# A change to a kernel

A Trainium2 kernel in raw Bass. Each change is traced through the code before it is run; then its result is given, and at the end why.

## The kernel

This version passes the check below. Parts that the changes do not touch are left out, as marked.

~~~python
from contextlib import ExitStack
import numpy as np
import concourse.bass as bass
from concourse import mybir
ALU = mybir.AluOpType
ACT = mybir.ActivationFunctionType
AX = mybir.AxisListType
F32 = mybir.dt.float32
BF16 = mybir.dt.bfloat16
I32 = mybir.dt.int32
I16 = mybir.dt.int16
B, CH, T = 16, 64, 256
H, D = 8, 8
HID = 1024
P = 128
TILES = B // 2
UNITS = 2 * H
KC = T // P
EPS = 1e-5
SCORE_SCALE = 1.0 / float(np.sqrt(np.float32(D)))
Q_TERMS = (0, 0, 0, 1, 1, 2)
K_TERMS = (0, 1, 2, 0, 1, 0)
# ... lines 23 to 28 stand in the diff
E4M3_MAGIC = 1.5 * 2.0 ** 20
E4M3_MIN_NORMAL = 2.0 ** -6
# ... lines 31 to 33 left out
def rope_tables():
    theta = (1.0 / np.float32(10000.0) ** (np.arange(0, D // 2, 2, dtype=np.float32) / np.float32(D // 2)))
# ... lines 36 to 44 left out
def flamingo_layer(nc, x, ctx, g_xattn, g_ffn, w_heads, b_heads, wo_bv, w_gating, w_linear, cos_sin, ident, out):
# ... lines 46 to 48 left out
    parts_dram = nc.dram_tensor("parts_dram", (2, 2, P, TERMS, T), BF16, kind="Internal").ap()
    max_dram = nc.dram_tensor("max_dram", (2, 2, 2, UNITS, P), BF16, kind="Internal").ap()
    with ExitStack() as stack:
        def sb(name, shape, dt):
            return stack.enter_context(nc.sbuf_tensor(name, shape, dt))
        def sem(name):
            return stack.enter_context(nc.semaphore(name))
        x_sb = sb("x_sb", [P, TILES * T], F32)
# ... lines 57 to 60 left out
        w_out = sb("w_out", [P, CH + 1], F32)
        w_o, bv_sb = w_out[:, 0:CH], w_out[:, CH:CH + 1]
        rope_sb = sb("rope_sb", [P, 2, T], F32)
        ident_f = sb("ident_f", [P, P], F32)
        ident_b = sb("ident_b", [P, P], BF16)
        b_proj = sb("b_proj", [P, 5], F32)
        gates = sb("gates", [P, 2], F32)
# ... lines 68 to 73 stand in the diff
        norm1 = [sb(f"norm1_{n}", [P, TILES], F32) for n in range(4)]
        stats2 = sb("stats2", [P, 6], F32)
        moments2 = sb("moments2", [P, 2], F32)
        norm2 = [sb(f"norm2_{n}", [P, 1], F32) for n in range(4)]
# ... lines 78 to 83 left out
        parts = sb("parts", [P, 3, 2 * T], BF16)
        q_exp = [sb(f"q_exp{p}", [P, UNITS * T], BF16) for p in range(2)]
# ... lines 86 to 95 stand in the diff
        xn2_pow = sb("xn2_pow", [P, T], F32)
        xn2_sum = sb("xn2_sum", [P, T], F32)
        xn_b = sb("xn_b", [P, TILES * T], BF16)
        xn_t = sb("xn_t", [P, 2, KC, HALF], BF16)
        w_stage = sb("w_stage", [P, 2 * HID], F32)
        w_pow = sb("w_pow", [P, 2 * HID], F32)
        w_sum = sb("w_sum", [P, 2 * HID], F32)
# ... lines 103 to 114 stand in the diff
        max_ps = [bank(f"max_ps{n}") for n in range(2)]
        pv_ps = [bank(f"pv_ps{n}") for n in range(2)]
# ... lines 117 to 123 stand in the diff
        x_loaded = sem("x_loaded")
        w_loaded = sem("w_loaded")
        consts_loaded = sem("consts_loaded")
        g_loaded = sem("g_loaded")
        wts_loaded = sem("wts_loaded")
        wts_pow = sem("wts_pow")
        wts_sum = sem("wts_sum")
        wts_ready = sem("wts_ready")
        zeroed_v = sem("zeroed_v")
        zeroed_p = sem("zeroed_p")
        gates_ready = sem("gates_ready")
# ... lines 135 to 143 left out
        v_ready = sem("v_ready")
# ... lines 145 to 152 left out
        expanded = [sem(f"expanded{s}") for s in range(2)]
# ... lines 154 to 159 stand in the diff
        scores_done = sem("scores_done")
        exp_done = sem("exp_done")
        pv_done = sem("pv_done")
        ot_ready = sem("ot_ready")
        inv_ready = sem("inv_ready")
        scaled = sem("scaled")
        onorm_ready = sem("onorm_ready")
        wo_done = sem("wo_done")
        y_ready = sem("y_ready")
        x1_ready = sem("x1_ready")
        ln2 = sem("ln2")
        xn2_ready = sem("xn2_ready")
# ... lines 172 to 175 left out
        up_done = sem("up_done")
        gelu_ready = sem("gelu_ready")
        act_ready = sem("act_ready")
        act8_ready = sem("act8_ready")
        down_done = sem("down_done")
        ffnb_ready = sem("ffnb_ready")
        out_ready = sem("out_ready")
        out_stored = sem("out_stored")
        W_DMAS = 5
        CONST_DMAS = 5
# ... lines 186 to 192 stand in the diff
            eng.wait_ge(s, count)
        def cols(i, n):
            return bass.ds(i * n, n)
# ... lines 196 to 205 left out
        def is_step(k, *steps):
            return isinstance(k, int) and k in steps
        def rsqrt_start(eng, s, count, moments, norm):
            value, half, y, _ = norm
            eng.tensor_scalar(value, moments, EPS, None, ALU.add).then_inc(s, 1)
            eng.tensor_scalar(half, moments, EPS, -0.5, ALU.add, ALU.mult).then_inc(s, 1)
            eng.wait_ge(s, count + 1)
            eng.tensor_scalar(y.bitcast(I32), value.bitcast(I32), 1, None, ALU.logical_shift_right).then_inc(s, 1)
            eng.wait_ge(s, count + 3)
            eng.tensor_scalar(y.bitcast(I32), y.bitcast(I32), -1.0, float(0x5F3759DF), ALU.mult, ALU.add).then_inc(s, 1)
        def rsqrt_newton(eng, s, count, norm):
            _, half, y, work = norm
            eng.wait_ge(s, count)
            if y.shape[1] == 1:
                eng.scalar_tensor_tensor(work, y, y, half, ALU.mult, ALU.mult).then_inc(s, 1)
                eng.wait_ge(s, count + 1)
            else:
                eng.tensor_tensor(work, y, y, ALU.mult).then_inc(s, 1)
                eng.wait_ge(s, count + 1)
                count += 1
                eng.tensor_tensor(work, work, half, ALU.mult).then_inc(s, 1)
                eng.wait_ge(s, count + 1)
            eng.scalar_tensor_tensor(y, work, 1.5, y, ALU.add, ALU.mult).then_inc(s, 1)
        block = stack.enter_context(nc.Block())
        @block.sync
        def _(sp):
            def load_tiles(dst, src, first, last, loaded):
                for s in range(2):
                    sp.dma_start(dst[64 * s:64 * s + 64, first * T:last * T].rearrange("c (i t) -> c i t", t=T),
                                 src[s][:, first:last, :]).then_inc(loaded, 16)
            load_tiles(x_sb, x_tiles, 0, 1, x0_loaded)
# ... lines 237 to 250 stand in the diff
            def send_out(i, p):
                part_sems = (part0_ready, part1_ready, part2_ready)
                for part, (first, count) in enumerate(((0, 3), (3, 2), (5, 1))):
                    sp.wait_ge(part_sems[part], i + 1)
                    src = parts[:, part:part + 1, 0:T].broadcast_to((P, count, T))
                    sp.dma_start(parts_dram[p, 0][:, first:first + count, :], src).then_inc(parts_stored, 16)
                for first, count in ((0, 3), (3, 2), (5, 1)):
# ... lines 258 to 284 left out
            run_steps(sp, step)
            for i in range(TILES):
                sp.wait_ge(out_ready, i + 1)
                for s in range(2):
                    sp.dma_start(out_tiles[s][:, i, :], x_sb[64 * s:64 * s + 64, i * T:(i + 1) * T]).then_inc(
                        out_stored, 16)
# ... lines 291 to 296 stand in the diff
            pool.wait_ge(zeroed_p, 3)
            nc.gpsimd.memset(k_exp[1][MAX_ROW:MAX_ROW + 2, :].bitcast(F32), BF16_ONES).then_inc(zeroed_p, 1)
            def load_weights(n):
                wait(pool, wts_sum, n)
                if n < 2:
                    src = w_gating[n].rearrange("(c p) f -> p c f", p=P)
                    stage = w_stage[:].rearrange("p (c f) -> p c f", c=KC)
                else:
                    src = w_linear.rearrange("(f p) t -> p f t", p=P)
                    stage = w_stage[:].rearrange("p (f t) -> p f t", t=T)
                pool.dma_start(stage, src).then_inc(wts_loaded, 16)
            def add_weights(n):
                pool.wait_ge(wts_pow, 2 * n + 2)
                wait(pool, wts_ready, n)
                nc.gpsimd.tensor_tensor(w_sum[:], w_stage[:], w_pow[:], ALU.add).then_inc(wts_sum, 1)
            def round_weights(n):
                pool.wait_ge(wts_sum, n + 1)
                nc.gpsimd.tensor_tensor((w_gate8, w_up8, w_down8)[n][:], w_sum[:], w_pow[:],
                                        ALU.subtract).then_inc(wts_ready, 1)
            def split_parts(i):
                pool.wait_ge(qk_ready, i + 1)
                pool.wait_ge(part0_ready, i + 1)
                wait(pool, part2_ready, i)
                wait(pool, part1_ready, i)
                nc.gpsimd.tensor_tensor(left1[:], qk[:], parts[:, 0, :], ALU.subtract).then_inc(left_ready, 1)
                pool.wait_ge(left_ready, i + 1)
# ... lines 323 to 336 stand in the diff
                wait(pool, left_ready, i)
                wait(pool, part0_ready, i)
# ... lines 339 to 344 stand in the diff
                                        ALU.add).then_inc(x1_ready, 1)
            def round_second(i):
                pool.wait_ge(xn2_ready, 3 * i + 3)
                wait(pool, xnb_ready, i)
                nc.gpsimd.tensor_tensor(xn2_sum[:], xn2[:], xn2_pow[:], ALU.add).then_inc(xn2_summed, 1)
                pool.wait_ge(xn2_summed, i + 1)
                nc.gpsimd.tensor_tensor(xn_b[:, cols(i, T)], xn2_sum[:], xn2_pow[:],
                                        ALU.subtract).then_inc(xnb_ready, 1)
            load_weights(0)
            pool.wait_ge(zeroed_p, 4)
            pool.wait_ge(w_loaded, 16 * W_DMAS)
# ... lines 356 to 387 stand in the diff
            w_blocks = w_proj[:].rearrange("c (n d) -> c n d", d=P)
            for s in range(2):
                act.dma_start(w_blocks[64 * s:64 * s + 64, :, 64 * s:64 * s + 64], w_heads).then_inc(w_loaded, 16)
# ... lines 391 to 406 stand in the diff
                    gates_ready, 1)
                act.wait_ge(gates_ready, 2)
                nc.scalar.activation(gated_bo[:], out_bias[:], ACT.Copy, scale=tanh_g[:, 0:1]).then_inc(
                    gates_ready, 1)
            def take_rope(i, direct):
                src, dst = (misc_b, rope_a) if direct else (misc_a, rope_b)
# ... lines 413 to 430 left out
            def take_part1(i):
                act.wait_ge(left_ready, i + 1)
                nc.scalar.copy(parts[:, 1, :], left1[:]).then_inc(part1_ready, 1)
            def take_y(i):
                act.wait_ge(wo_done, i + 1)
                wait(act, x1_ready, i)
                if is_step(i, 0):
# ... lines 438 to 443 stand in the diff
                nc.scalar.copy(xn_t[:, first // 4, :, at], turned_rows(bank)[:, :, at]).then_inc(xt_ready, 1)
            def step(k, par, project, split, maxima, exps, finish):
                for u in range(UNITS):
                    if exps:
                        act.wait_ge(scores_done, UNITS * k + u + 1)
# ... lines 449 to 454 stand in the diff
                        take_part1(k + 2)
                    if u == 5 and is_step(k, -2):
                        take_bias()
                    if u == 6 and maxima:
# ... lines 459 to 506 stand in the diff
                    nc.vector.bn_stats(stats[:, i, :], x_sb[:, i * T:(i + 1) * T]).then_inc(ln1, 1)
                for n, i in enumerate(tiles):
                    dve.wait_ge(ln1, base + n + 1)
                    nc.vector.bn_aggr(moments[:, i, :], stats[:, i, :]).then_inc(ln1, 1)
                dve.wait_ge(ln1, base + 2 * count)
                norm = [n[:, first:first + count] for n in norm1]
# ... lines 513 to 516 left out
                base += 2 * count + 4 + steps * NEWTON_STEPS
                dve.wait_ge(ln1, base)
                for i in tiles:
                    nc.vector.tensor_scalar(xn_sb[:, i * T:(i + 1) * T], x_sb[:, i * T:(i + 1) * T],
                                            moments[:, i, 0:1], norm1[2][:, i:i + 1], ALU.subtract,
                                            ALU.mult).then_inc(xn_ready, 1)
# ... lines 523 to 528 stand in the diff
                nc.vector.memset(v_ext[p][:], 0.0).then_inc(zeroed_v, 1)
            dve.wait_ge(zeroed_v, 6)
            for p in range(2):
                pairs = v_ext[p][:].rearrange("p (n b) r -> p n b r", b=2)
                for hl in range(2):
# ... lines 534 to 587 stand in the diff
                nc.vector.tensor_scalar(w_pow[:].bitcast(I32), w_stage[:].bitcast(I32), F32_EXPONENT, None,
                                        ALU.bitwise_and).then_inc(wts_pow, 1)
                dve.wait_ge(wts_pow, 2 * n + 1)
                nc.vector.tensor_scalar(w_pow[:], w_pow[:], E4M3_MAGIC, E4M3_MAGIC * E4M3_MIN_NORMAL, ALU.mult,
                                        ALU.max).then_inc(wts_pow, 1)
            def step(k, par, project, split, maxima, exps, finish):
                for u in range(UNITS):
                    if maxima:
                        i = k + 1
# ... lines 597 to 668 stand in the diff
            def project_bias():
                pe.wait_ge(consts_loaded, 16 * CONST_DMAS)
                pe.wait_ge(zeroed_v, 11)
                pe.wait_ge(rope_done, 4)
                for s in range(2):
                    mm = nc.tensor.matmul(misc_b[64 * s:64 * s + 64, 0:1], w_o, bv_sb, start=True, stop=True)
# ... lines 675 to 697 left out
            def scores(i, p, u):
                wait(pe, exp_done, UNITS * i + u - 1)
                at = (u // H * H + HEAD_ORDER[u % H]) * T
                for c in range(KC):
                    mm = nc.tensor.matmul(exp_ps[u % 2][:, c * T:(c + 1) * T], k_exp[p][:, at + c * P:at + (c + 1) * P],
                                          q_exp[p][:, at:at + T], start=True, stop=True)
                mm.then_inc(scores_done, 1)
            def weigh(i, p, n):
                s, hl = n // 2, n % 2
# ... lines 707 to 727 stand in the diff
                mm.then_inc(wo_done, 1)
            def turn_rows(bank, first, count):
                pe.wait_ge(xnb_ready, first + count)
                for c in range(KC):
                    for i in range(first, first + count):
                        mm = nc.tensor.transpose(turned_rows(bank)[:, c, i % 4 * P:(i % 4 + 1) * P],
                                                 xn_b[:, i * T + c * P:i * T + (c + 1) * P], ident_b[:])
                mm.then_inc(xt_done, 1)
            def step(k, par, project, split, maxima, exps, finish):
                def capped(i, by):
                    return by * (min(i, TILES - 1) + 1) if isinstance(i, int) else by * (i + 1)
                if is_step(k, -2):
                    project_bias()
                for u in range(UNITS):
                    if maxima:
                        if u % H == 0:
                            pe.wait_ge(expanded[u // H], EXPANDED * (k + 2))
                        maximum_scores(k + 1, 1 - par, u)
                    if exps:
                        if u % H == 0:
                            pe.wait_ge(max_loaded[u // H], 16 * (k + 1))
# ... lines 749 to 794 stand in the diff
            pe.wait_ge(wts_ready, 2)
            pe.wait_ge(xt_ready, 1)
# ... lines 797 to 824 stand in the diff
    from concourse.bass_utils import run_bass_kernel_spmd
# ... lines 826 to 831 left out
    heads = (L0_xattn_Wq, np.asarray(L0_xattn_Wq)[partner], L0_xattn_Wk, np.asarray(L0_xattn_Wk)[partner], L0_xattn_Wv)
# ... lines 833 to 848 left out
~~~

## The check

Each version is built for the chip and then run in the instruction-level simulator with its race detector on. The run must end, and the outputs must be finite and agree with the reference within bounds. A version can fail by a data race, a semaphore race, a deadlock, NaN or inf, wrong values, a read of memory that it has not written, or a refusal by the build. The simulator fills memory that was never written with NaN and refuses most reads of bytes that still belong to an earlier tile. The race detector takes semaphore waits and drains, with what follows from them, as order. Queue order serves between TensorE's matmuls and transposes, except in the row-tile case below; on another engine it does not order a compute instruction's write after an earlier compute instruction's read, whatever the distance. It also counts as data races, when nothing orders them, two engines on one PSUM bank and 32-partition quadrant, reads included; two matmuls from different row tiles of one tiling mode into one bank and quadrant; and two Pool instructions in which different Q7 cores both read or both write the same 16 partitions, the cores being counted from each operand's start partition. A wait on an engine's compute instruction covers its earlier compute instructions. Most reads of SBUF or PSUM bytes last written under another tensor's name are refused, padding included.

## Change 1, to the kernel above

~~~diff
--- before.py
+++ after.py
@@ -23,6 +23,7 @@
 TERMS = len(Q_TERMS)
 MAX_ROW = 64
 F_CH = HID // P
+PAIRS = F_CH // 2
 ROWS = TILES * P
 HALF = ROWS // 2
 HEAD_ORDER = (0, 2, 4, 6, 1, 3, 5, 7)
@@ -68,6 +69,7 @@
         tanh_g = sb("tanh_g", [P, 2], F32)
         out_bias = sb("out_bias", [P, 1], F32)
         gated_bo = sb("gated_bo", [P, 1], F32)
+        one_and_half = sb("one_and_half", [P, 1], F32)
         zero_rows = sb("zero_rows", [2, H * T], BF16)
         stats = sb("stats", [P, TILES, 6], F32)
         moments = sb("moments", [P, TILES, 2], F32)
@@ -86,10 +88,11 @@
         k_exp = [sb(f"k_exp{p}", [P, UNITS * T], BF16) for p in range(2)]
         v_ext = [sb(f"v_ext{p}", [P, KC * 2 * H, 32], F32) for p in range(2)]
         max_cols = sb("max_cols", [P, 2, UNITS], F32)
-        max_rows = sb("max_rows", [UNITS, 2, 2, P], BF16)
+        max_parts = sb("max_parts", [P, 2, 2, UNITS], BF16)
+        max_rows = sb("max_rows", [2 * UNITS, 2, P], BF16)
         probs = sb("probs", [P, 8, KC * T], F32)
         o_t = sb("o_t", [P, 2, T], F32)
-        inv_sum = sb("inv_sum", [P, 2, 16], F32)
+        inv_sum = sb("inv_sum", [P, 2 * T // 32, 2], F32)
         o_norm = sb("o_norm", [P, 2, T], F32)
         attn_y = sb("attn_y", [P, T], F32)
         xn2 = sb("xn2", [P, T], F32)
@@ -103,12 +106,13 @@
         w_gate8 = sb("w_gate8", [P, KC * HID], BF16)
         w_up8 = sb("w_up8", [P, KC * HID], BF16)
         w_down8 = sb("w_down8", [P, F_CH * T], BF16)
-        gelu_b = sb("gelu_b", [P, 2, HALF], BF16)
-        act_b = sb("act_b", [P, 2, HALF], BF16)
-        act_pow = sb("act_pow", [P, 2, HALF], BF16)
-        act_sum = sb("act_sum", [P, 2, HALF], F32)
-        act8 = sb("act8", [P, F_CH * ROWS], BF16)
-        ffn_b = sb("ffn_b", [P, TILES // 2, T], BF16)
+        gelu_b = sb("gelu_b", [P, 2, 2 * HALF], BF16)
+        up_b = sb("up_b", [P, 2, 2 * HALF], BF16)
+        act_b = sb("act_b", [P, 2, 2 * HALF], BF16)
+        act_pow = sb("act_pow", [P, 2, 2 * HALF], BF16)
+        act_sum = sb("act_sum", [P, 2, 2 * HALF], F32)
+        act8 = sb("act8", [P, 2 * F_CH * HALF], BF16)
+        ffn_b = sb("ffn_b", [P, TILES * T], BF16)
         def bank(name):
             return stack.enter_context(nc.psum_tensor(name, [P, 512], F32))
         exp_ps = [bank(f"exp_ps{n}") for n in range(2)]
@@ -117,7 +121,10 @@
         misc_a = bank("misc_a")
         misc_b = bank("misc_b")
         ffn_ps = (max_ps, exp_ps)
+        turned_max = misc_a[0:2 * UNITS, 0:P // 2].bitcast(BF16)
         last_ps = (pv_ps[1], misc_b, exp_ps[0], exp_ps[1])
+        def pair(buffer, slot):
+            return buffer[:, slot]
         def turned_rows(bank):
             return bank[:].bitcast(BF16).rearrange("p (c r) -> p c r", c=KC)
         x0_loaded = sem("x0_loaded")
@@ -154,6 +161,7 @@
         max_done = sem("max_done")
         reduced = sem("reduced")
         maxt_done = sem("maxt_done")
+        maxpart_ready = sem("maxpart_ready")
         maxrow_ready = sem("maxrow_ready")
         max_stored = [sem(f"max_stored{s}") for s in range(2)]
         max_loaded = [sem(f"max_loaded{s}") for s in range(2)]
@@ -186,7 +194,7 @@
         PARTS_STORED = 6 * 16
         EXPANDED = 3 * 16
         NEWTON_STEPS = 3
-        LN_STEPS = 6 + 2 * NEWTON_STEPS
+        LN_STEPS = 6 + 4 * NEWTON_STEPS
         def wait(eng, s, count):
             if isinstance(count, int) and count <= 0:
                 return
@@ -237,14 +245,20 @@
             load_tiles(ctx_sb, ctx_tiles, 0, 1, ctx0_loaded)
             load_tiles(x_sb, x_tiles, 1, TILES, x_loaded)
             load_tiles(ctx_sb, ctx_tiles, 1, TILES, ctx_loaded)
+            for n, g in enumerate((g_xattn, g_ffn)):
+                sp.dma_start(gates[:, n:n + 1], g.broadcast_to((P, 1))).then_inc(g_loaded, 16)
+            sp.wait_ge(zeroed_v, 2)
+            for g in range(4):
+                sp.dma_start(w_out[32 * g:32 * g + 16, :], wo_bv[16 * g:16 * g + 16, :]).then_inc(consts_loaded, 16)
+            sp.dma_start(ident_f[:], ident).then_inc(consts_loaded, 16)
             def fetch_ctx(i, p):
                 wait(sp, v_done, i - 1)
                 for s in range(2):
                     src = ctx_tiles[s][:, bass.ds(i, 1), :].rearrange("c i t -> c (i t)")
                     sp.dma_start(ctx_v[p][64 * s:64 * s + 64, :], src).then_inc(ctx_v_loaded[p], 16)
             def max_trip(i, p, s):
-                sp.wait_ge(maxrow_ready, 4 * i + 2 * s + 2)
-                sp.dma_start(max_dram[p, s].rearrange("j u q -> u j q"), max_rows[:, s]).then_inc(max_stored[s], 16)
+                sp.wait_ge(maxrow_ready, 2 * i + s + 1)
+                sp.dma_start(max_dram[p, s].rearrange("j u q -> (j u) q"), max_rows[:, s]).then_inc(max_stored[s], 16)
                 sp.wait_ge(max_stored[s], 16 * (i + 1))
                 sp.dma_start(q_exp[p][MAX_ROW:MAX_ROW + 2, s * H * T:(s + 1) * H * T],
                              max_dram[p, s].rearrange("j u q -> j (u q)")).then_inc(max_loaded[s], 16)
@@ -291,6 +305,7 @@
             sp.wait_ge(out_stored, 16 * 2 * TILES)
         @block.gpsimd
         def _(pool):
+            nc.gpsimd.memset(one_and_half[:], 1.5)
             nc.gpsimd.memset(zero_rows[:], 0.0).then_inc(zeroed_p, 1)
             nc.gpsimd.memset(q_exp[1][:].bitcast(F32), 0.0).then_inc(zeroed_p, 1)
             nc.gpsimd.memset(k_exp[1][:].bitcast(F32), 0.0).then_inc(zeroed_p, 1)
@@ -323,14 +338,15 @@
                 pool.wait_ge(part1_ready, i + 1)
                 nc.gpsimd.tensor_tensor(parts[:, 2, :], left1[:], parts[:, 1, :],
                                         ALU.subtract).then_inc(part2_ready, 1)
-            def rotate(i):
-                def of_both(t):
-                    return t.rearrange("p (n t) -> p n t", n=2)
-                table = [rope_sb[:, n:n + 1, :].broadcast_to((P, 2, T)) for n in range(2)]
+            def of_both(t):
+                return t.rearrange("p (n t) -> p n t", n=2)
+            table = [rope_sb[:, n:n + 1, :].broadcast_to((P, 2, T)) for n in range(2)]
+            def rotate_by_cos(i):
                 pool.wait_ge(rope_done, 4 * i + 2)
                 wait(pool, qk_ready, i)
                 nc.gpsimd.tensor_tensor(of_both(by_cos[:]), of_both(rope_a[:]), table[0],
                                         ALU.mult).then_inc(cos_done, 1)
+            def rotate_by_sin(i):
                 pool.wait_ge(rope_done, 4 * i + 4)
                 nc.gpsimd.tensor_tensor(of_both(by_sin[:]), of_both(rope_b[:]), table[1],
                                         ALU.mult).then_inc(sin_done, 1)
@@ -339,6 +355,19 @@
                 pool.wait_ge(cos_done, i + 1)
                 pool.wait_ge(sin_done, i + 1)
                 nc.gpsimd.tensor_tensor(qk[:], by_cos[:], by_sin[:], ALU.add).then_inc(qk_ready, 1)
+            norm2_ap = [n[:] for n in norm2]
+            def second_newton(i):
+                _, half, y, work = norm2_ap
+                for n in range(NEWTON_STEPS):
+                    base = LN_STEPS * i + 6 + 4 * n
+                    pool.wait_ge(ln2, base)
+                    nc.gpsimd.tensor_tensor(work, y, y, ALU.mult).then_inc(ln2, 1)
+                    pool.wait_ge(ln2, base + 1)
+                    nc.gpsimd.tensor_tensor(work, work, half, ALU.mult).then_inc(ln2, 1)
+                    pool.wait_ge(ln2, base + 2)
+                    nc.gpsimd.tensor_tensor(work, work, one_and_half[:], ALU.add).then_inc(ln2, 1)
+                    pool.wait_ge(ln2, base + 3)
+                    nc.gpsimd.tensor_tensor(y, work, y, ALU.mult).then_inc(ln2, 1)
             def residual(i):
                 pool.wait_ge(y_ready, i + 1)
                 nc.gpsimd.tensor_tensor(x_sb[:, cols(i, T)], x_sb[:, cols(i, T)], attn_y[:],
@@ -356,32 +385,39 @@
             def step(k, par, project, split, maxima, exps, finish):
                 if split:
                     split_parts(k + 2)
-                if is_step(k, -2, -1, 0):
-                    add_weights(k + 2)
-                    if k < 0:
-                        load_weights(k + 3)
                 if finish:
                     residual(k - 1)
-                if project:
-                    rotate(k + 3)
-                if finish:
+                    if project:
+                        rotate_by_cos(k + 3)
+                    second_newton(k - 1)
+                    if project:
+                        rotate_by_sin(k + 3)
                     round_second(k - 1)
-                if is_step(k, -2, -1, 0):
-                    round_weights(k + 2)
+                elif project:
+                    rotate_by_cos(k + 3)
+                    rotate_by_sin(k + 3)
+                for n, (add_in, round_in) in enumerate(((-2, -1), (TILES - 3, TILES - 3), (TILES - 1, TILES - 1))):
+                    if is_step(k, add_in):
+                        add_weights(n)
+                        if n < 2:
+                            load_weights(n + 1)
+                    if is_step(k, round_in):
+                        round_weights(n)
             run_steps(pool, step)
             residual(TILES - 1)
-            def round_hidden(j, f, half, slot):
-                pool.wait_ge(act_ready, 4 * j + 4)
-                at = bass.ds(f * ROWS + half * HALF, HALF)
-                nc.gpsimd.tensor_tensor(act8[:, at], act_sum[:, slot, :], act_pow[:, slot, :],
-                                        ALU.subtract).then_inc(act8_ready, 1)
-            for f in range(F_CH):
-                round_hidden(f, f, 0, f % 2)
-                if f == 3:
+            def round_hidden(m, slot):
+                pool.wait_ge(act_ready, 4 * m + 4)
+                nc.gpsimd.tensor_tensor(act8[:, bass.ds(m * 2 * HALF, 2 * HALF)], pair(act_sum, slot),
+                                        pair(act_pow, slot), ALU.subtract).then_inc(act8_ready, 1)
+            for m in range(PAIRS):
+                if m == 0:
+                    second_newton(TILES - 1)
+                if m == 1:
                     round_second(TILES - 1)
-            with pool.Fori(0, F_CH // 2, 1) as t:
-                for n in range(2):
-                    round_hidden(F_CH + 2 * t + n, 2 * t + n, 1, n)
+                round_hidden(m, m % 2)
+            with pool.Fori(PAIRS, 2 * PAIRS - 1, 2) as m:
+                round_hidden(m, 0)
+                round_hidden(m + 1, 1)
         @block.scalar
         def _(act):
             act.wait_ge(zeroed_v, 1)
@@ -391,16 +427,10 @@
             for s in range(2):
                 act.dma_start(b_proj[64 * s:64 * s + 64, :], b_heads).then_inc(w_loaded, 16)
             act.dma_start(rope_sb[:], cos_sin).then_inc(w_loaded, 16)
-            for n, g in enumerate((g_xattn, g_ffn)):
-                act.dma_start(gates[:, n:n + 1], g.broadcast_to((P, 1))).then_inc(g_loaded, 16)
-            act.wait_ge(zeroed_v, 2)
-            for g in range(4):
-                act.dma_start(w_out[32 * g:32 * g + 16, :], wo_bv[16 * g:16 * g + 16, :]).then_inc(consts_loaded, 16)
-            act.dma_start(ident_f[:], ident).then_inc(consts_loaded, 16)
-            act.wait_ge(g_loaded, 32)
-            nc.scalar.activation(tanh_g[:], gates[:], ACT.Tanh).then_inc(gates_ready, 1)
             act.wait_ge(w_loaded, 16 * W_DMAS)
             def take_bias():
+                act.wait_ge(g_loaded, 32)
+                nc.scalar.activation(tanh_g[:], gates[:], ACT.Tanh).then_inc(gates_ready, 1)
                 act.wait_ge(gates_ready, 1)
                 act.wait_ge(bias_done, 1)
                 nc.scalar.activation(out_bias[:], misc_b[:, 0:1], ACT.Identity, bias=b_proj[:, 4:5]).then_inc(
@@ -438,6 +468,10 @@
                     act.wait_ge(gates_ready, 3)
                 nc.scalar.activation(attn_y[:], misc_a[:, 0:T], ACT.Identity, bias=gated_bo[:],
                                      scale=tanh_g[:, 0:1]).then_inc(y_ready, 1)
+            def take_max(i, s):
+                act.wait_ge(maxt_done, 2 * i + s + 1)
+                wait(act, max_stored[s], 16 * i)
+                nc.scalar.copy(max_rows[:, s], turned_max).then_inc(maxrow_ready, 1)
             def take_turned(n, bank, first, count):
                 act.wait_ge(xt_done, n + 1)
                 at = slice(first % 4 * P, (first % 4 + count) * P)
@@ -449,6 +483,8 @@
                         wait(act, pv_done, 4 * k + u // 4 - 1)
                         nc.scalar.activation(probs[:, u % 8, :], exp_ps[u % 2][:], ACT.Exp,
                                              scale=SCORE_SCALE).then_inc(exp_done, 1)
+                    if u == 2 and exps:
+                        take_max(k, 1)
                     if u == 1 and split:
                         take_part0(k + 2)
                     if u == 4 and split:
@@ -459,48 +495,45 @@
                         take_v(k + 1, 1 - par)
                     if u == 7 and finish:
                         take_y(k - 1)
-                    if u == 11 and project:
+                    if u == 9 and project:
                         take_rope(k + 3, True)
+                    if u == 10 and maxima:
+                        take_max(k + 1, 0)
                     if u == 13 and project:
                         take_rope(k + 3, False)
                     if u == 12 and is_step(k, TILES - 2):
                         take_turned(0, misc_b, 0, 4)
             run_steps(act, step)
-            def gelu(j, slot):
+            def gelu(j, slot, chunk):
                 act.wait_ge(up_done, j + 1)
-                nc.scalar.activation(gelu_b[:, slot, :], ffn_ps[slot][0][:],
-                                     ACT.Gelu_apprx_tanh).then_inc(gelu_ready, 1)
-            def take_down(i, bank, slot):
+                at = slice(chunk * HALF, (chunk + 1) * HALF)
+                nc.scalar.activation(gelu_b[:, slot, at], ffn_ps[chunk][0][:], ACT.Gelu_apprx_tanh).then_inc(
+                    gelu_ready, 1)
+                nc.scalar.copy(up_b[:, slot, at], ffn_ps[chunk][1][:]).then_inc(gelu_ready, 1)
+            def take_down(i, bank):
                 act.wait_ge(down_done, i + 1)
-                nc.scalar.copy(ffn_b[:, slot, :], bank[:, 0:T]).then_inc(ffnb_ready, 1)
-            for f in range(F_CH):
-                gelu(f, f % 2)
-                if f == 1:
+                nc.scalar.copy(ffn_b[:, cols(i, T)], bank[:, 0:T]).then_inc(ffnb_ready, 1)
+            def gelu_pair(m, slot):
+                wait(act, act_ready, 4 * (m - 2) + 1)
+                for chunk in range(2):
+                    gelu(2 * m + chunk, slot, chunk)
+            for m in range(PAIRS):
+                gelu_pair(m, m % 2)
+                if m == 0:
                     take_y(TILES - 1)
-                if f == 3:
+                if m == 1:
                     take_turned(1, misc_b, TILES // 2, TILES // 2 - 1)
             take_turned(2, misc_a, TILES - 1, 1)
-            def second_half(t, first):
-                for n in range(2):
-                    gelu(F_CH + 2 * t + n, n)
-                if not first:
-                    act.wait_ge(out_ready, t)
-                take_down(t, pv_ps[0], 0)
-            second_half(0, True)
-            with act.Fori(1, F_CH // 2, 1) as t:
-                second_half(t, False)
+            with act.Fori(PAIRS, 2 * PAIRS - 1, 2) as m:
+                for slot in range(2):
+                    gelu_pair(m + slot, slot)
+                    take_down(m + slot - PAIRS, pv_ps[0])
             for n in range(TILES // 2):
-                if n == 0:
-                    act.wait_ge(out_ready, TILES // 2)
-                take_down(TILES // 2 + n, last_ps[n], n)
+                take_down(TILES // 2 + n, last_ps[n])
         @block.vector
         def _(dve):
             nc.vector.memset(w_proj[:], 0.0).then_inc(zeroed_v, 1)
             nc.vector.memset(w_out[:], 0.0).then_inc(zeroed_v, 1)
-            nc.vector.memset(q_exp[0][:].bitcast(F32), 0.0)
-            nc.vector.memset(k_exp[0][:].bitcast(F32), 0.0).then_inc(zeroed_v, 1)
-            dve.wait_ge(zeroed_v, 3)
-            nc.vector.memset(k_exp[0][MAX_ROW:MAX_ROW + 2, :].bitcast(F32), BF16_ONES).then_inc(zeroed_v, 1)
             def first_norm(first, count, base):
                 tiles = range(first, first + count)
                 for i in tiles:
@@ -523,6 +556,10 @@
                 return base
             dve.wait_ge(x0_loaded, 32)
             first_steps = first_norm(0, 1, 0)
+            nc.vector.memset(q_exp[0][:].bitcast(F32), 0.0)
+            nc.vector.memset(k_exp[0][:].bitcast(F32), 0.0).then_inc(zeroed_v, 1)
+            dve.wait_ge(zeroed_v, 3)
+            nc.vector.memset(k_exp[0][MAX_ROW:MAX_ROW + 2, :].bitcast(F32), BF16_ONES).then_inc(zeroed_v, 1)
             dve.wait_ge(x_loaded, 32)
             first_norm(1, TILES - 1, first_steps)
             for p in range(2):
@@ -534,54 +571,56 @@
                     nc.vector.memset(pairs[:, :, hl, 16 + hl], 1.0).then_inc(zeroed_v, 1)
             dve.wait_ge(consts_loaded, 16 * CONST_DMAS)
             nc.vector.tensor_copy(ident_b[:], ident_f[:]).then_inc(zeroed_v, 1)
-            def max_row(i, s):
-                src = (misc_b if s == 0 else misc_a)[0:UNITS, 0:P]
-                dve.wait_ge(maxt_done, 2 * i + s + 1)
-                wait(dve, max_stored[s], 16 * i)
-                nc.vector.tensor_scalar(max_rows[:, s, 0, :], src, -1.0, None, ALU.mult).then_inc(maxrow_ready, 1)
-                dve.wait_ge(maxrow_ready, 4 * i + 2 * s + 1)
-                nc.vector.scalar_tensor_tensor(max_rows[:, s, 1, :], src, -1.0, max_rows[:, s, 0, :], ALU.mult,
-                                               ALU.subtract).then_inc(maxrow_ready, 1)
-            def divide_start(i, s):
-                dve.wait_ge(pv_done, 4 * i + 2 * s + 2)
-                nc.vector.transpose(o_t[:, s, :], pv_ps[s][:, 0:T]).then_inc(ot_ready, 1)
-                dve.wait_ge(ot_ready, 2 * i + s + 1)
-                blocks = o_t[:, s, :].rearrange("p (n r) -> p n r", r=32)
-                nc.vector.reciprocal(inv_sum[:, s, :].rearrange("p (n b) -> p n b", b=2),
-                                     blocks[:, :, 16:18]).then_inc(inv_ready, 1)
-            def divide_end(i, s):
-                dve.wait_ge(inv_ready, 2 * i + s + 1)
-                heads = o_t[:, s, :].rearrange("p (n r) -> p n r", r=32)[:, :, 0:16].rearrange(
-                    "p n (b d) -> p n b d", b=2)
-                inv = inv_sum[:, s, :].rearrange("p (n b o) -> p n b o", b=2, o=1).broadcast_to((P, T // 32, 2, D))
-                nc.vector.tensor_tensor(heads, heads, inv, ALU.mult).then_inc(scaled, 1)
-                dve.wait_ge(scaled, 2 * i + s + 1)
-                wait(dve, wo_done, i)
-                nc.vector.transpose(o_norm[:, s, :], o_t[:, s, :]).then_inc(onorm_ready, 1)
-            norm2_ap = [n[:] for n in norm2]
+            def max_high(i, s):
+                dve.wait_ge(reduced, UNITS * i + H * (s + 1))
+                wait(dve, maxt_done, 2 * (i - 1) + s + 1)
+                nc.vector.tensor_scalar(max_parts[:, s, 0, :], max_cols[:, s, :], -1.0, None,
+                                        ALU.mult).then_inc(maxpart_ready, 1)
+            def max_low(i, s):
+                dve.wait_ge(maxpart_ready, 4 * i + 2 * s + 1)
+                nc.vector.scalar_tensor_tensor(max_parts[:, s, 1, :], max_cols[:, s, :], -1.0, max_parts[:, s, 0, :],
+                                               ALU.mult, ALU.subtract).then_inc(maxpart_ready, 1)
+            blocks = o_t[:].rearrange("p s t -> p (s t)").rearrange("p (n r) -> p n r", r=32)
+            def divide(i, p, part):
+                if part == 0:
+                    dve.wait_ge(pv_done, 4 * (i + 1))
+                    nc.vector.transpose(o_t[:].rearrange("p s t -> p (s t)"), pv_ps[p][:]).then_inc(ot_ready, 1)
+                if part == 1:
+                    dve.wait_ge(ot_ready, i + 1)
+                    nc.vector.reciprocal(inv_sum[:], blocks[:, :, 16:18]).then_inc(inv_ready, 1)
+                if part == 2:
+                    dve.wait_ge(inv_ready, i + 1)
+                    heads = blocks[:, :, 0:16].rearrange("p n (b d) -> p n b d", b=2)
+                    inv = inv_sum[:].rearrange("p n (b o) -> p n b o", o=1).broadcast_to((P, 2 * T // 32, 2, D))
+                    nc.vector.tensor_tensor(heads, heads, inv, ALU.mult).then_inc(scaled, 1)
+                if part == 3:
+                    dve.wait_ge(scaled, i + 1)
+                    wait(dve, wo_done, i)
+                    nc.vector.transpose(o_norm[:].rearrange("p s t -> p (s t)"),
+                                        o_t[:].rearrange("p s t -> p (s t)")).then_inc(onorm_ready, 1)
             def second_stats(i):
                 dve.wait_ge(x1_ready, i + 1)
                 nc.vector.bn_stats(stats2[:], x_sb[:, cols(i, T)]).then_inc(ln2, 1)
+            def second_moments(i):
                 dve.wait_ge(ln2, LN_STEPS * i + 1)
                 nc.vector.memset(norm2[3][:], 0.0)
                 nc.vector.bn_aggr(moments2[:], stats2[:]).then_inc(ln2, 1)
             def second_guess(i):
                 dve.wait_ge(ln2, LN_STEPS * i + 2)
-                rsqrt_start(dve, ln2, LN_STEPS * i + 2, moments2[:, 1:2], norm2_ap)
-            def second_newton(i, n):
-                rsqrt_newton(dve, ln2, LN_STEPS * i + 6 + 2 * n, norm2_ap)
+                rsqrt_start(dve, ln2, LN_STEPS * i + 2, moments2[:, 1:2], [n[:] for n in norm2])
             def second_apply(i):
                 dve.wait_ge(ln2, LN_STEPS * (i + 1))
                 wait(dve, xnb_ready, i)
                 nc.vector.tensor_scalar(xn2[:], x_sb[:, cols(i, T)], moments2[:, 0:1], norm2[2][:], ALU.subtract,
                                         ALU.mult).then_inc(xn2_ready, 1)
-            def second_powers(i):
-                dve.wait_ge(xn2_ready, 3 * i + 1)
-                nc.vector.tensor_scalar(xn2_pow[:].bitcast(I32), xn2[:].bitcast(I32), F32_EXPONENT, None,
-                                        ALU.bitwise_and).then_inc(xn2_ready, 1)
-                dve.wait_ge(xn2_ready, 3 * i + 2)
-                nc.vector.tensor_scalar(xn2_pow[:], xn2_pow[:], E4M3_MAGIC, E4M3_MAGIC * E4M3_MIN_NORMAL, ALU.mult,
-                                        ALU.max).then_inc(xn2_ready, 1)
+            def second_powers(i, part):
+                dve.wait_ge(xn2_ready, 3 * i + 1 + part)
+                if part == 0:
+                    nc.vector.tensor_scalar(xn2_pow[:].bitcast(I32), xn2[:].bitcast(I32), F32_EXPONENT, None,
+                                            ALU.bitwise_and).then_inc(xn2_ready, 1)
+                else:
+                    nc.vector.tensor_scalar(xn2_pow[:], xn2_pow[:], E4M3_MAGIC, E4M3_MAGIC * E4M3_MIN_NORMAL,
+                                            ALU.mult, ALU.max).then_inc(xn2_ready, 1)
             def weight_powers(n):
                 dve.wait_ge(wts_loaded, 16 * (n + 1))
                 wait(dve, wts_ready, n)
@@ -597,72 +636,72 @@
                         s, h = u // H, u % H
                         dve.wait_ge(max_done, UNITS * i + u + 1)
                         if h == 0:
-                            wait(dve, maxt_done, 2 * (i - 1) + s + 1)
+                            wait(dve, maxpart_ready, 4 * (i - 1) + 2 * s + 2)
                         nc.vector.tensor_reduce(max_cols[:, s, 2 * h:2 * h + 2],
                                                 max_ps[u % 2][:].rearrange("p (c t) -> p c t", c=KC),
                                                 AX.X, ALU.max).then_inc(reduced, 1)
-                    if u == 1 and exps:
-                        max_row(k, 1)
-                    if u == 2 and finish:
-                        divide_start(k - 1, 1)
-                    if u == 3 and finish:
-                        divide_end(k - 1, 1)
+                    if u == 0 and exps:
+                        max_low(k, 1)
+                    if u in (2, 3, 4, 5) and finish:
+                        divide(k - 1, 1 - par, u - 2)
+                    if u == 8 and maxima:
+                        max_high(k + 1, 0)
                     if u == 9 and maxima:
-                        max_row(k + 1, 0)
-                    if u == 10 and exps:
-                        divide_start(k, 0)
-                    if u == 11 and exps:
-                        divide_end(k, 0)
+                        max_low(k + 1, 0)
                     if u == 9 and finish:
                         second_stats(k - 1)
                     if u == 10 and finish:
+                        second_moments(k - 1)
+                    if u == 11 and finish:
                         second_guess(k - 1)
-                    if u == 12 and finish:
-                        second_newton(k - 1, 0)
-                        second_newton(k - 1, 1)
-                    if u == 13 and finish:
-                        second_newton(k - 1, 2)
+                    if u == 14 and finish:
                         second_apply(k - 1)
-                    if u == 14 and finish:
-                        second_powers(k - 1)
-                if is_step(k, -3, -2, -1):
-                    weight_powers(k + 3)
+                    if u == 15 and finish:
+                        second_powers(k - 1, 0)
+                    if u == 15 and maxima:
+                        max_high(k + 1, 1)
+                    if u == 15 and finish:
+                        second_powers(k - 1, 1)
+                    if u == 4 and is_step(k, TILES - 1):
+                        weight_powers(2)
+                if is_step(k, -3, 0):
+                    weight_powers(k // 3 + 1)
             run_steps(dve, step)
-            divide_start(TILES - 1, 1)
-            divide_end(TILES - 1, 1)
-            def hidden(j, slot):
-                dve.wait_ge(gelu_ready, j + 1)
-                nc.vector.tensor_tensor(act_b[:, slot, :], gelu_b[:, slot, :], ffn_ps[slot][1][:],
-                                        ALU.mult).then_inc(act_ready, 1)
-                dve.wait_ge(act_ready, 4 * j + 1)
-                wait(dve, act8_ready, j - 1)
-                nc.vector.tensor_scalar(act_pow[:, slot, :].bitcast(I16), act_b[:, slot, :].bitcast(I16),
-                                        BF16_EXPONENT, None, ALU.bitwise_and).then_inc(act_ready, 1)
-                dve.wait_ge(act_ready, 4 * j + 2)
-                nc.vector.tensor_scalar(act_pow[:, slot, :], act_pow[:, slot, :], E4M3_MAGIC,
-                                        E4M3_MAGIC * E4M3_MIN_NORMAL, ALU.mult, ALU.max).then_inc(act_ready, 1)
-                dve.wait_ge(act_ready, 4 * j + 3)
-                nc.vector.tensor_tensor(act_sum[:, slot, :], act_b[:, slot, :], act_pow[:, slot, :],
-                                        ALU.add).then_inc(act_ready, 1)
-            def output(i, slot):
+            for part in range(4):
+                divide(TILES - 1, 1, part)
+            def hidden(m, slot):
+                product, power = pair(act_b, slot), pair(act_pow, slot)
+                dve.wait_ge(gelu_ready, 4 * m + 4)
+                nc.vector.tensor_tensor(product, pair(gelu_b, slot), pair(up_b, slot), ALU.mult).then_inc(act_ready, 1)
+                dve.wait_ge(act_ready, 4 * m + 1)
+                wait(dve, act8_ready, m - 1)
+                nc.vector.tensor_scalar(power.bitcast(I16), product.bitcast(I16), BF16_EXPONENT, None,
+                                        ALU.bitwise_and).then_inc(act_ready, 1)
+                dve.wait_ge(act_ready, 4 * m + 2)
+                nc.vector.tensor_scalar(power, power, E4M3_MAGIC, E4M3_MAGIC * E4M3_MIN_NORMAL, ALU.mult,
+                                        ALU.max).then_inc(act_ready, 1)
+                dve.wait_ge(act_ready, 4 * m + 3)
+                nc.vector.tensor_tensor(pair(act_sum, slot), product, power, ALU.add).then_inc(act_ready, 1)
+            def output(i):
                 dve.wait_ge(ffnb_ready, i + 1)
-                nc.vector.scalar_tensor_tensor(x_sb[:, cols(i, T)], ffn_b[:, slot, :], tanh_g[:, 1:2],
+                nc.vector.scalar_tensor_tensor(x_sb[:, cols(i, T)], ffn_b[:, cols(i, T)], tanh_g[:, 1:2],
                                                x_sb[:, cols(i, T)], ALU.mult, ALU.add).then_inc(out_ready, 1)
-            for f in range(F_CH):
-                hidden(f, f % 2)
-                if f == 2:
+            for m in range(PAIRS):
+                hidden(m, m % 2)
+                if m == 0:
                     second_stats(TILES - 1)
+                    second_moments(TILES - 1)
                     second_guess(TILES - 1)
-                    for n in range(NEWTON_STEPS):
-                        second_newton(TILES - 1, n)
+                if m == 1:
                     second_apply(TILES - 1)
-                    second_powers(TILES - 1)
-            with dve.Fori(0, F_CH // 2, 1) as t:
-                for n in range(2):
-                    hidden(F_CH + 2 * t + n, n)
-                output(t, 0)
+                    second_powers(TILES - 1, 0)
+                    second_powers(TILES - 1, 1)
+            with dve.Fori(PAIRS, 2 * PAIRS - 1, 2) as m:
+                for slot in range(2):
+                    hidden(m + slot, slot)
+                    output(m + slot - PAIRS)
             for n in range(TILES // 2):
-                output(TILES // 2 + n, n)
+                output(TILES // 2 + n)
         @block.tensor
         def _(pe):
             pe.wait_ge(w_loaded, 16 * W_DMAS)
@@ -707,21 +746,20 @@
                 pe.wait_ge(exp_done, UNITS * i + 4 * n + 4)
                 if n == 0:
                     pe.wait_ge(v_ready, 2 * (i + 1))
-                if hl == 0:
-                    wait(pe, ot_ready, 2 * (i - 1) + s + 1)
+                    wait(pe, ot_ready, i - 1)
                 for c in range(KC):
                     for g in range(4):
-                        mm = nc.tensor.matmul(pv_ps[s][32 * g:32 * g + 32, 0:T],
+                        mm = nc.tensor.matmul(pv_ps[p][32 * g:32 * g + 32, s * T:(s + 1) * T],
                                               v_ext[p][:, (c * 2 + s) * H + 2 * g + hl, :],
                                               probs[:, (4 * n + g) % 8, c * T:(c + 1) * T],
                                               start=(hl == 0 and c == 0), stop=(hl == 1 and c == KC - 1))
                 mm.then_inc(pv_done, 1)
             def turn_maxima(i, s):
-                pe.wait_ge(reduced, UNITS * i + H * (s + 1))
-                nc.tensor.transpose((misc_b if s == 0 else misc_a)[0:UNITS, 0:P], max_cols[:, s, :],
-                                    ident_f[:]).then_inc(maxt_done, 1)
+                pe.wait_ge(maxpart_ready, 4 * i + 2 * s + 2)
+                nc.tensor.transpose(turned_max, max_parts[:, s].rearrange("p j u -> p (j u)"),
+                                    ident_b[:]).then_inc(maxt_done, 1)
             def out_projection(i):
-                pe.wait_ge(onorm_ready, 2 * (i + 1))
+                pe.wait_ge(onorm_ready, i + 1)
                 for s in range(2):
                     mm = nc.tensor.matmul(misc_a[64 * s:64 * s + 64, 0:T], w_o, o_norm[:, s, :], start=True,
                                           stop=True)
@@ -749,46 +787,46 @@
                         scores(k, par, u)
                     if u == 1 and finish:
                         weigh(k - 1, 1 - par, 3)
-                    if u == 1 and exps:
+                    if u == 2 and exps:
                         wait(pe, rope_done, capped(k + 2, 4))
+                        wait(pe, maxrow_ready, 2 * k + 1)
                         wait(pe, y_ready, k - 1)
                         turn_maxima(k, 1)
                     if u == 3 and maxima:
                         wait(pe, rope_done, capped(k + 2, 4))
-                        wait(pe, maxrow_ready, 4 * k + 2)
                         project_v(k + 1, 1 - par)
-                    if u == 6 and finish:
-                        wait(pe, maxrow_ready, capped(k, 4))
+                    if u == 7 and finish:
+                        wait(pe, maxrow_ready, capped(k, 2))
                         out_projection(k - 1)
-                    if u == 8 and maxima:
-                        wait(pe, v_ready, 2 * (k + 2))
-                        turn_maxima(k + 1, 0)
-                    if u == 10 and project:
+                    if u == 8 and project:
                         if is_step(k, -2):
                             pe.wait_ge(gates_ready, 2)
-                        wait(pe, maxrow_ready, 4 * (k + 1) + 2)
+                        wait(pe, v_ready, 2 * (k + 2))
                         project_half(k + 3, True)
+                    if u == 10 and maxima:
+                        wait(pe, y_ready, k)
+                        wait(pe, maxrow_ready, 2 * (k + 1))
+                        turn_maxima(k + 1, 0)
                     if u == 12 and project:
                         wait(pe, rope_done, 4 * (k + 3))
-                        wait(pe, maxrow_ready, 4 * (k + 1))
-                        wait(pe, y_ready, k)
+                        wait(pe, maxrow_ready, 2 * (k + 1) + 1)
                         project_half(k + 3, False)
                     if u == 10 and is_step(k, TILES - 2):
-                        pe.wait_ge(maxrow_ready, 4 * (k + 1) + 2)
+                        pe.wait_ge(v_ready, 2 * TILES)
                         turn_rows(misc_b, 0, 4)
                     if u in (5, 9, 13) and exps:
                         weigh(k, par, (u - 5) // 4)
             run_steps(pe, step)
             def gate_and_up(j, f, half, slot):
-                wait(pe, act_ready, 4 * (j - 2) + 1)
+                wait(pe, gelu_ready, 2 * (j - 1))
                 for w, dst in zip((w_gate8, w_up8), ffn_ps[slot]):
                     for c in range(KC):
                         mm = nc.tensor.matmul(dst[:], w[:, bass.ds(f * P + c * HID, P)], xn_t[:, half, c, :],
                                               start=(c == 0), stop=(c == KC - 1))
                 mm.then_inc(up_done, 1)
-            def down(i, bank):
+            def down(at, bank):
                 for f in range(F_CH):
-                    mm = nc.tensor.matmul(bank[:, 0:T], act8[:, bass.ds(i * P + f * ROWS, P)],
+                    mm = nc.tensor.matmul(bank[:, 0:T], act8[:, bass.ds(at + f * HALF, P)],
                                           w_down8[:, f * T:(f + 1) * T], start=(f == 0), stop=(f == F_CH - 1))
                 mm.then_inc(down_done, 1)
             weigh(TILES - 1, 1, 3)
@@ -797,28 +835,28 @@
             for f in range(F_CH):
                 gate_and_up(f, f, 0, f % 2)
                 if f == 1:
-                    pe.wait_ge(maxrow_ready, 4 * TILES)
+                    pe.wait_ge(maxrow_ready, 2 * TILES)
                     out_projection(TILES - 1)
                 if f == 3:
                     turn_rows(misc_b, TILES // 2, TILES // 2 - 1)
             pe.wait_ge(y_ready, TILES)
             turn_rows(misc_a, TILES - 1, 1)
             pe.wait_ge(xt_ready, 3)
-            def second_half(t, first):
+            def second_half(m, first):
                 for n in range(2):
-                    gate_and_up(F_CH + 2 * t + n, 2 * t + n, 1, n)
+                    gate_and_up(2 * m + n, 2 * (m - PAIRS) + n, 1, n)
                 if first:
                     pe.wait_ge(wts_ready, 3)
-                    pe.wait_ge(act8_ready, F_CH)
+                    pe.wait_ge(act8_ready, PAIRS)
                 else:
-                    pe.wait_ge(ffnb_ready, t)
-                down(t, pv_ps[0])
-            second_half(0, True)
-            with pe.Fori(1, F_CH // 2, 1) as t:
-                second_half(t, False)
-            pe.wait_ge(act8_ready, 2 * F_CH)
+                    pe.wait_ge(ffnb_ready, m - PAIRS)
+                down((m - PAIRS) * P, pv_ps[0])
+            second_half(PAIRS, True)
+            with pe.Fori(PAIRS + 1, 2 * PAIRS, 1) as m:
+                second_half(m, False)
+            pe.wait_ge(act8_ready, 2 * PAIRS)
             for n in range(TILES // 2):
-                down(TILES // 2 + n, last_ps[n])
+                down(F_CH * HALF + n * P, last_ps[n])
 def kernel(x, ctx_2048, g_xattn, g_ffn, L0_xattn_Wq, L0_xattn_bq, L0_xattn_Wk, L0_xattn_bk, L0_xattn_Wv, L0_xattn_bv,
            L0_xattn_Wo, L0_xattn_bo, L0_ffn_w_gating, L0_ffn_w_linear):
     import concourse.bacc as bacc
~~~

### Trace

1. The diff, in order.
- Constants and buffers: `PAIRS`=4, `one_and_half`, `max_parts`, `max_rows` [32,2,128], `inv_sum` [P,16,2]; the hidden-layer buffers are doubled, `up_b` is new, `ffn_b` holds 8 tiles.
- PSUM: `turned_max` in misc_a; `LN_STEPS` 12→18.
- SP: takes the gate, `w_out` and identity loads; `max_trip` has new counts.
- Pool: `one_and_half` memset, rotation split in two, `second_newton`, weights moved to other steps, `round_hidden` by pairs.
- ACT: `take_max`, tanh moved into `take_bias`, `up_b` copy, `take_down` per tile.
- DVE: memsets moved, `max_high`/`max_low`, `divide` for a whole tile, hidden by pairs.
- PE: `pv_ps[p]` per tile parity, bf16 `turn_maxima`, new waits, `down` offsets.

2. Space. Hidden buffers: gelu_b, up_b, act_b, act_pow 4096 B each and act_sum 8192 B, against 12288 B before; ffn_b +2048. Growth is about 14 KiB per partition. Several allocations are left out, so the total cannot be formed exactly. The printed tensors plus likely sizes for those hidden stay under about 208 KiB, narrowly.

3. Start-up. Do moved loads starve anything? `CONST_DMAS = 5`: four w_out plus ident_f, still 5. `g_loaded` gets 32. SP's `wait_ge(zeroed_v, 2)` needs DVE's first two memsets only. zeroed_v keeps its order: 1 w_proj, 2 w_out, 3 q/k_exp, 4 ones, 5-6 v_ext, 7-10 ones, 11 ident_b. Every old threshold keeps its meaning.

4. `one_and_half` has no increment. Who orders its read? The next Pool memset increments zeroed_p, and Pool runs `pool.wait_ge(zeroed_p, 4)` before any step. A wait on a later compute instruction covers the engine's earlier compute instructions, so it is written before `second_newton`.

5. Maxima on DVE. Tile i=k+1: reduce u=0..7 fills max_cols[:,0]; at u=8 `max_high` waits reduced 16i+8, at u=9 `max_low` waits maxpart 4i+1. For s=1, high is at u=15 (reduced 16i+16), low at u=0 of the next step (4i+3). Overwrite of max_cols: h=0 waits `4 * (i - 1) + 2 * s + 2`; for s=1 this is 4i, reached at u=0 of the same step, before u=8. max_parts reuse waits maxt_done 2(i-1)+s+1. The last tile's low runs in step 7, where exps holds.

6. misc_a now takes both maxima transposes. PE sequence in step k: u=2 turn(k,1), u=7 out_projection(k-1), u=10 turn(k+1,0), u=12 project_half False.
- u=2 waits rope_done, maxrow 2k+1 (turn(k,0) copied), y_ready k-1.
- u=7 waits maxrow 2(k+1).
- u=10 waits y_ready k and maxrow 2(k+1).
- u=12 waits maxrow 2(k+1)+1.

Is rope covered at u=10 for k=-1, with no exps? Yes, at u=3 `capped(k + 2, 4)` gives 8. misc_b: u=3 project_v after rope, u=8 waits v_ready 2(k+2). Each old content is read before the next write.

7. Shapes. `turned_max` is misc_a[0:32, 0:64] as bf16 [32,128]; the input is [128,32] bf16 with ident_b. The PSUM page of the Trainium skill says a 2-byte transpose is correct for unit step, even runs and 4-byte starts, which holds. ScalarE may read any dtype from PSUM. Row j*16+u matches "(j u) q" of max_dram. max_rows[:, s] is rewritten only after max_stored[s] 16i. ident_b precedes the use through zeroed_v 11 in `project_bias`.

8. Can ACT, PE and DVE lock up? ACT u=2 `take_max(k,1)` needs PE u=2, which needs DVE low at u=0. max_loaded[1] is needed only at PE u=8. PE u=10 needs y_ready k: ACT u=7 after PE u=7, after DVE divide u=2..5, after PE `weigh(k-1,..,3)` at u=1. Acyclic in the printed lines.

9. `weigh`: both s share bank pv_ps[p]. Does s=1's `start` clear a running sum? s=0 is complete after n=1, and n=2 starts afterwards; only bits are cleared, the data stay, as the PSUM page states. Within n=2, start comes at c=0, one quadrant each g. Reuse waits ot_ready i-1, i.e. tile i-2 transposed. DVE reads the other parity's bank while PE writes this one.

10. `divide`: [P,512] transpose gives 16 blocks of 32; inv [P,16,2,8] matches heads. Is o_t overwritten while part 3 of i-1 reads it? Part 0 waits pv_done 4(i+1); PE had waited onorm_ready i in out_projection(i-1) before that weigh. Ordered. o_norm waits wo_done i.

11. ln2: stats 1, aggr 1, rsqrt_start 4, Newton 3×4 = 18 = LN_STEPS. Tile 0: Pool waits 6,7,8,9; 10..13; 14..17; apply waits 18. Two engines increment, but bn_stats of the next tile waits x1_ready, issued by Pool after Newton, and apply waited the full count. The unsignalled memset of norm2[3] precedes bn_aggr's increment and follows a wait at 18i+1. The formula y*(1.5+half*y*y) is intact.

12. Pool chain in a finish step: residual (ACT u=7), cos (rope_done+2, ACT u=9), Newton (DVE u=11), sin (ACT u=13), round_second (DVE u=15). DVE u=14 needs Newton, which needs only earlier u. by_sin reuse is covered by cos's qk_ready wait.

13. Weights: DVE powers at k=-3, 0, and 7 (u=4); Pool adds at -2, 5, 7, rounds at -1, 5, 7. powers(1) at k=0 waits wts_ready 1 (round at -1); powers(2) waits wts_loaded 48 and wts_ready 2, both from k=5. run_steps is left out; steps 5 to 7 differ in their flags from the steady ones, so they would have integer k.

14. Hidden: gelu_ready is 4 per pair; `hidden` waits 4m+4. gate j waits 2(j-1), covering both reads of chunk j-2. gelu_b/up_b reuse waits act_ready 4(m-2)+1; act_pow and act_sum wait act8_ready m-1. Tail m=0: Pool Newton precedes round_hidden(0); DVE hidden(1) needs act8_ready 0; apply at m=1 then follows Newton, and hidden(2) needs act8_ready 1. No cycle.

15. act8: pair m writes 1024m; f=2m+c lies at 512f. down first half: n*128+512f; second: 4096+n*128+512f. Loops give m=4,6 on ACT/DVE/Pool and 4 then 5..7 on PE. pv_ps[0] reuse waits ffnb_ready m-4. up in bf16 adds one rounding, a small change.

16. Forecast: no fault found. The riskiest new access is the shared misc_a transpose at u=10; `wait(pe, y_ready, k)` and `wait(pe, maxrow_ready, 2 * (k + 1))` close it. Residual doubt: space, and the hidden SP and run_steps lines.

Verdict before the run: it passes the check (chance of passing: 84 in 100).

### Result

The version passed the check.

## Why change 1 passed

A near version failed with a data race:

~~~text
RaceCondition: Single-core race (core 0)
WRITE(w_stage) without proper synchronization with prior op READ(w_stage) which is Pool instruction #163, but this WRITE is only synchronized with Pool instructions through #145.
Prior Instruction I-737 :  PL TensorTensor wait:S[wts_ready]>=2 out=[dt.float32@w_sum_set:[[2048, 128], [1, 2048]]] in=[dt.float32@w_stage_set:[[2048, 128], [1, 2048]], dt.float32@w_pow_set:[[2048, 128], [1, 2048]]] op=AluOpType.add  update:S[wts_sum]++1
[cut]
~~~

From that version to this one:

~~~diff
--- before.py
+++ after.py
@@ -107,9 +107,9 @@
         w_up8 = sb("w_up8", [P, KC * HID], BF16)
         w_down8 = sb("w_down8", [P, F_CH * T], BF16)
-        pairs_a = w_stage[:].bitcast(BF16).rearrange("p (m n r) -> p m n r", m=2, n=2)
-        pairs_b = w_pow[:].bitcast(BF16).rearrange("p (m n r) -> p m n r", m=2, n=2)
-        gelu_b, up_b = pairs_a[:, 0], pairs_a[:, 1]
-        act_b, act_pow = pairs_b[:, 0], pairs_b[:, 1]
-        act_sum = w_sum[:].rearrange("p (n r) -> p n r", n=2)
+        gelu_b = sb("gelu_b", [P, 2, 2 * HALF], BF16)
+        up_b = sb("up_b", [P, 2, 2 * HALF], BF16)
+        act_b = sb("act_b", [P, 2, 2 * HALF], BF16)
+        act_pow = sb("act_pow", [P, 2, 2 * HALF], BF16)
+        act_sum = sb("act_sum", [P, 2, 2 * HALF], F32)
         act8 = sb("act8", [P, 2 * F_CH * HALF], BF16)
         ffn_b = sb("ffn_b", [P, TILES * T], BF16)
~~~

The place that could most easily have broken is the storage of the hidden layer. The passing version gives it its own tensors, for example `gelu_b = sb("gelu_b", [P, 2, 2 * HALF], BF16)`.

The near version laid `gelu_b, up_b` over `w_stage`, `act_b, act_pow` over `w_pow` and `act_sum` over `w_sum`. Its message names the earlier access: Pool instruction #163, a TensorTensor that reads w_stage and w_pow and waits for wts_ready>=2. In the code that is `add_weights(2)`, which runs in step k = 7. The message cuts off the writer. Likely it is ACT's first `gelu` or the `up_b` copy beside it.

ACT waits only `up_done` there: for m = 0, `wait(act, act_ready, 4 * (m - 2) + 1)` has count -7 and returns. PE's first gate matmuls wait `wts_ready` 2, which tile 1 of the weights met in k = 5, not `wts_sum` 3 or `wts_ready` 3. So nothing orders that write after the add; the message says it is synchronized only through Pool #145.

The deciding rule comes from the check: a write must be ordered after an earlier read on another engine. Separate tensors remove the shared bytes. The run shows that they fit; a run on a chip is not run.

The trace in hindsight. The forecast was right. Step 14 traces the hidden buffers' reuse, and step 2 treats them as separate allocations; neither compares them with the weight staging, where the near version broke.

Step 2 is false: "against 12288 B before". gelu_b, act_b and act_pow held 2048 B each and act_sum 4096 B, 10240 B in all. Its "about 14 KiB" is therefore wrong: 24576 - 10240 + 2048 = 16384 B, about 16 KiB, less a few hundred bytes for the smaller max_rows.

Step 2's total under the limit was a guess over hidden sizes, and step 13 guessed integer k from the left-out run_steps. The pass settles the space doubt and the doubt about the hidden SP and run_steps lines for this run.

To carry over. When a change enlarges buffers of a late phase, check whether they have their own bytes; if they are views of an earlier phase's staging, find the wait that puts the first new write after the last old read on the other engine.
